# A change to a kernel

A Trainium2 kernel in raw Bass. Each change is traced through the code before it is run; then its result is given, and at the end why.

## The inputs

From the reference program:

~~~python
kernel_name = 'mk_gnn_ffn_d4_gnn_r8_fc1d30'
~~~

The reference program's inputs, by name, type and shape:

~~~text
x: float32 [512, 512]
src: int32 [8704]
dst: int32 [8704]
edge_attr_2: float32 [8704, 2]
edge_weight: float32 [8704]
L0_gnn_Wq: float32 [512, 512]
L0_gnn_bq: float32 [512]
L0_gnn_Wk: float32 [512, 512]
L0_gnn_bk: float32 [512]
L0_gnn_Wv: float32 [512, 512]
L0_gnn_bv: float32 [512]
L0_gnn_Wo: float32 [512, 512]
L0_gnn_bo: float32 [512]
L0_ffn_ln1_g: float32 [512]
L0_ffn_ln1_b: float32 [512]
L0_ffn_Wq: float32 [512, 512]
L0_ffn_bq: float32 [512]
L0_ffn_Wk: float32 [512, 512]
L0_ffn_bk: float32 [512]
L0_ffn_Wv: float32 [512, 512]
L0_ffn_bv: float32 [512]
L0_ffn_Wo: float32 [512, 512]
L0_ffn_bo: float32 [512]
L0_ffn_gate_W: float32 [512, 8]
L0_ffn_gate_b: float32 [8]
L0_ffn_W1: float32 [8, 512, 2048]
L0_ffn_b1: float32 [8, 2048]
L0_ffn_W2: float32 [8, 2048, 512]
L0_ffn_b2: float32 [8, 512]
L1_gnn_Wl: float32 [3, 512, 512]
L1_gnn_bl: float32 [3, 512]
L1_gnn_Wr: float32 [3, 512, 512]
L1_gnn_br: float32 [3, 512]
L1_gnn_We: float32 [3, 2, 512]
L1_gnn_att: float32 [3, 512]
L1_gnn_b_out: float32 [3, 512]
L1_gnn_gamma: float32 [3, 512]
L1_gnn_beta: float32 [3, 512]
L1_ffn_ln_g: float32 [512]
L1_ffn_ln_b: float32 [512]
L1_ffn_attn_w: float32 [512, 512]
L1_ffn_attn_b: float32 [512]
L1_ffn_gate_w: float32 [8, 512]
L1_ffn_fc1_w: float32 [8, 2048, 512]
L1_ffn_fc1_b: float32 [8, 2048]
L1_ffn_fc2_w: float32 [8, 512, 2048]
L1_ffn_fc2_b: float32 [8, 512]
L1_ffn_next_w: float32 [512, 512]
L1_ffn_next_b: float32 [512]
L2_gnn_weight: float32 [512, 512]
L2_gnn_bias: float32 [512]
L2_ffn_gate_w: float32 [512, 16]
L2_ffn_w1: float32 [16, 512, 256]
L2_ffn_b1: float32 [16, 256]
L2_ffn_w2: float32 [16, 256, 512]
L2_ffn_b2: float32 [16, 512]
L2_ffn_sw1: float32 [512, 256]
L2_ffn_sb1: float32 [256]
L2_ffn_sw2: float32 [256, 512]
L2_ffn_sb2: float32 [512]
L3_gnn_gate_W: float32 [512, 4]
L3_gnn_gate_b: float32 [4]
L3_gnn_Wl: float32 [4, 2, 512, 512]
L3_gnn_bl: float32 [4, 2, 512]
L3_gnn_Wr: float32 [4, 2, 512, 512]
L3_ffn_router_w: float32 [8, 512]
L3_ffn_w_gate: float32 [8, 512, 1024]
L3_ffn_w_up: float32 [8, 512, 1024]
L3_ffn_w_down: float32 [8, 1024, 512]
~~~

## The kernel

This version passes the check below. Parts that the changes do not touch are left out, as marked.

~~~python
from contextlib import ExitStack
import concourse.bass as bass
import numpy as np
from concourse import mybir
F32 = mybir.dt.float32
F16 = mybir.dt.float16
BF16 = mybir.dt.bfloat16
I32 = mybir.dt.int32
U32 = mybir.dt.uint32
F32R = mybir.dt.float32r
ALU = mybir.AluOpType
ACT = mybir.ActivationFunctionType
AX = mybir.AxisListType
P = 128
N = 512
D = 512
T = N // P
# ... lines 18 to 24 left out
EXPERTS = 8
NEG = -1e30
EPS = 1e-5
FAR = 2.0 ** 50
DEEP = 8
FAR_AHEAD = 16
ROW = D + 16
QUAD = 4
# ... lines 33 to 38 left out
        self.sem, self.base = sem, 0
    def at(self, n):
        return self.base + n
# ... lines 42 to 44 left out
class Chain:
    def __init__(self, eng, ticker):
        self.eng, self.t, self.n, self.loop = eng, ticker, 0, 0
    def link(self, ins):
        self.n += 1
        ins.then_inc(self.t.sem, 1)
        self.eng.wait_ge(self.t.sem, self.t.at(self.n) + self.loop)
    def close(self, total=None):
        self.t.base += self.n if total is None else total
def later(step, first):
    return not isinstance(step, int) or step >= first
# ... lines 56 to 59 left out
def sb(c, k, name, shape, dt=F32, side=None):
    k.uid += 1
    return c.enter_context(k.nc.sbuf_tensor(f"{name}_{k.uid}", shape, dt, side=side))
def signals(c, k, *names):
    new = len(names) - len(k.unused)
    own = [k.unused.pop() for _ in names[max(new, 0):]]
    for n in names[len(own):]:
        k.uid += 1
        own.append(Ticker(k.c.enter_context(k.nc.semaphore(f"{n}_{k.uid}"))))
    c.callback(k.unused.extend, own)
    return own
def done(*pairs):
    for ticker, n in pairs:
        ticker.base += n
# ... lines 74 to 109 left out
class EdgeSort:
# ... lines 111 to 124 left out
        self.slot_f, self.own = sb(c, k, "slot_f", [P, ET]), sb(c, k, "own", [P, EW * WORD])
        self.word = sb(c, k, "word", [P, EW])
    def vector(self, v):
        k, dst, ge, m, rank = self.k, self.dst, self.ge, self.m, self.rank
        off, n_b, tiles, end, slot_f, own = self.off, self.n_b, self.tiles, self.end, self.slot_f, self.own
        ch = Chain(v, k.dve_step)
# ... lines 131 to 185 left out
    def tensor(self, pe):
        k = self.k
        pe.wait_ge(k.counted.sem, k.counted.at(1))
        pe.matmul(k.ps[:, 7, 0:T], k.before[:], self.tot[:], start=True, stop=True)
        pe.matmul(k.ps[:, 7, T:2 * T], k.ones[:], self.tot[:], start=True, stop=True).then_inc(k.ranked.sem, 1)
# ... lines 191 to 210 left out
def split3(v, ch, parts, value, rest):
    ch.link(v.tensor_copy(parts[0], value))
    ch.link(v.tensor_tensor(rest, value, parts[0], ALU.subtract))
    ch.link(v.tensor_copy(parts[1], rest))
    ch.link(v.tensor_tensor(rest, rest, parts[1], ALU.subtract))
# ... lines 216 to 218 left out
        m = pe.matmul(k.ps[:, b, :], k.zero16[:, 0:P], k.zero16[:], start=True, stop=True)
    return m
class Adjacency:
# ... lines 222 to 232 stand in the diff
            parts = sb(c, k, "parts", [P, ET, 7], BF16)
            rest = sb(c, k, "rest", [P, ET, 2])
            oh_s, oh_d = [[sb(c, k, n, [P, N], BF16) for _ in range(self.AHEAD)] for n in ("oh_s", "oh_d")]
            stats, mv = sb(c, k, "stats", [P, T, 6]), sb(c, k, "mv", [P, T, 2])
            rstd = sb(c, k, "rstd", [P, T])
            with k.nc.Block() as block:
# ... lines 239 to 247 left out
                def _(v):
# ... lines 249 to 254 left out
                    def norm(i):
# ... lines 256 to 264 left out
                        elif n == T:
                            for t in range(T):
                                m = v.bn_aggr(mv[:, t, :], stats[:, t, :])
                            m.then_inc(self.stats.sem, 1)
                        elif n == T + 2:
                            v.wait_ge(self.root.sem, self.root.at(1))
                            ch.link(v.reciprocal(rstd[:], rstd[:]))
                        elif T + 3 <= n < 2 * T + 3:
                            t = n - T - 3
                            v.tensor_scalar(k.N[:, t, :], k.X[:, t, :], mv[:, t, 0:1], rstd[:, t:t + 1],
                                            ALU.subtract, ALU.mult).then_inc(self.normed.sem, 1)
                    for i in range(ET):
                        u = i % self.AHEAD
                        if i >= self.AHEAD:
                            v.wait_ge(k.mm.sem, k.mm.at(i - self.AHEAD + 1))
                        v.tensor_scalar(oh_s[u][:], k.ramp[:], k.drawn_src[:, i:i + 1], None, ALU.is_equal)
                        v.tensor_scalar(oh_d[u][:], k.ramp[:], k.drawn_dst[:, i:i + 1], None,
                                        ALU.is_equal).then_inc(k.ready.sem, 1)
# ... lines 283 to 285 left out
                def _(a):
                    a.wait_ge(self.stats.sem, self.stats.at(1))
                    a.activation(rstd[:], mv[:, :, 1], ACT.Sqrt, bias=k.eps[:, 0:1]).then_inc(self.root.sem, 1)
                    for f in range(T):
                        a.wait_ge(self.turned.sem, self.turned.at(f + 1))
                        a.activation(k.NT[:, f, :], k.ps[:, 1 + f % 3, :], ACT.Copy).then_inc(self.columns.sem, 1)
                @block.tensor
                def _(pe):
                    def turn(f):
                        if f == 0:
                            pe.wait_ge(self.normed.sem, self.normed.at(T))
                        if f == 3:
                            pe.wait_ge(self.columns.sem, self.columns.at(1))
# ... lines 299 to 301 left out
                        m.then_inc(self.turned.sem, 1)
                    clear_banks(pe, k, [0])
                    for i in range(ET):
# ... lines 305 to 312 left out
                        m.then_inc(k.mm.sem, 1)
                        if i >= ET - 16 and i % 4 == 0:
                            turn((i - ET + 16) // 4)
            done((k.mm, ET), (k.ready, ET), (k.slot[4], 16), (k.stored[0], 16 + 16 * len(self.empty)), (self.stats, 1), (self.root, 1),
                 (self.normed, T), (self.turned, T), (self.columns, T))
    def scalar(self, a):
# ... lines 319 to 331 stand in the diff
        v.tensor_copy(sums[:], k.ps[:, 0, 0:8 * T].rearrange("p (t c) -> p t c", t=T)).then_inc(self.summed.sem, 1)
        v.wait_ge(self.summed.sem, self.summed.at(1))
        v.tensor_scalar(k.inv_deg[:], sum_, 1.0, None, ALU.min)
# ... lines 335 to 354 stand in the diff
        for t in range(T):
# ... lines 356 to 362 stand in the diff
    nc = k.nc
    with ExitStack() as c:
        stats = sb(c, k, "stats", [P, T, 6])
        mv = sb(c, k, "mv", [P, T, 2])
        rstd = sb(c, k, "rstd", [P, T])
        with nc.Block() as block:
            if early is not None:
# ... lines 370 to 373 left out
            def _(v):
                ch = Chain(v, k.dve_step)
# ... lines 376 to 381 left out
                v.wait_ge(k.copied.sem, k.copied.at(1))
# ... lines 383 to 398 left out
                for f in (1, 3):
                    v.wait_ge(k.mm.sem, k.mm.at(f + 1))
# ... lines 401 to 403 left out
            def _(a):
                a.wait_ge(k.ready.sem, k.ready.at(1))
                a.activation(rstd[:], mv[:, :, 1], ACT.Sqrt, bias=k.eps[:, 0:1]).then_inc(k.copied.sem, 1)
                for f in (0, 2):
                    a.wait_ge(k.mm.sem, k.mm.at(f + 1))
# ... lines 409 to 419 left out
class Norm:
    def __init__(self, k, c, x, rows, cols, gain=None, gain_loaded=None):
        self.k, self.x, self.rows, self.cols, self.gain, self.gain_loaded = k, x, rows, cols, gain, gain_loaded
        self.stats, self.root, self.normed, self.turned, self.cols_v, self.cols_a = signals(
            c, k, "norm_stats", "norm_root", "normed_rows", "norm_turned", "norm_cols_v", "norm_cols_a")
        self.st, self.mv, self.rstd = sb(c, k, "stats", [P, T, 6]), sb(c, k, "mv", [P, T, 2]), sb(c, k, "rstd", [P, T])
    def vector(self, v):
        k, x, rows, mv, rstd, gain = self.k, self.x, self.rows, self.mv, self.rstd, self.gain
        ch = Chain(v, k.dve_step)
        for t in range(T):
            last = v.bn_stats(self.st[:, t, :], x[:, t, :])
        ch.link(last)
        for t in range(T):
            last = v.bn_aggr(mv[:, t, :], self.st[:, t, :])
        last.then_inc(self.stats.sem, 1)
        v.wait_ge(self.root.sem, self.root.at(1))
        ch.link(v.reciprocal(rstd[:], rstd[:]))
        steps = [lambda t: v.tensor_scalar(rows[:, t, :], x[:, t, :], mv[:, t, 0:1], rstd[:, t:t + 1],
                                           ALU.subtract, ALU.mult)]
        if gain:
            v.wait_ge(self.gain_loaded.sem, self.gain_loaded.at(32))
            steps += [lambda t: v.tensor_tensor(rows[:, t, :], rows[:, t, :], gain[0][:], ALU.mult),
                      lambda t: v.tensor_tensor(rows[:, t, :], rows[:, t, :], gain[1][:], ALU.add)]
        for step in steps[:-1]:
            for t in range(T):
                last = step(t)
            ch.link(last)
        for t in range(T):
            steps[-1](t).then_inc(self.normed.sem, 1)
        for f in (1, 3):
            v.wait_ge(self.turned.sem, self.turned.at(f + 1))
            v.tensor_copy(self.cols[:, f, :], k.ps[:, f, :]).then_inc(self.cols_v.sem, 1)
        ch.close()
    def scalar(self, a):
        k = self.k
        a.wait_ge(self.stats.sem, self.stats.at(1))
        a.activation(self.rstd[:], self.mv[:, :, 1], ACT.Sqrt, bias=k.eps[:, 0:1]).then_inc(self.root.sem, 1)
        for f in (0, 2):
            a.wait_ge(self.turned.sem, self.turned.at(f + 1))
            a.activation(self.cols[:, f, :], k.ps[:, f, :], ACT.Copy).then_inc(self.cols_a.sem, 1)
    def tensor(self, pe):
        k = self.k
        keep_busy(pe, k, 7, 9)
        for t in range(T):
            pe.wait_ge(self.normed.sem, self.normed.at(t + 1))
            for f in range(T):
                m = pe.transpose(k.ps[:, f, t * P:(t + 1) * P], self.rows[:, t, f * P:(f + 1) * P], k.ident[:])
                if t == T - 1:
                    m.then_inc(self.turned.sem, 1)
    def wait_cols(self, eng):
        eng.wait_ge(self.cols_v.sem, self.cols_v.at(2))
        eng.wait_ge(self.cols_a.sem, self.cols_a.at(2))
    def done(self):
        done((self.stats, 1), (self.root, 1), (self.normed, T), (self.turned, T), (self.cols_v, 2), (self.cols_a, 2))
def mm_rows(pe, k, bank, cols, w, start=True, stop=True):
    for t in range(T):
        for f in range(T):
            m = pe.matmul(k.ps[:, bank + t, :], cols[:, f, t * P:(t + 1) * P], w[:, f, :],
                          start=start and f == 0, stop=stop and f == T - 1)
    return m
def mm_cols(pe, k, bank, w, cols, start=True, stop=True):
# ... lines 481 to 485 left out
def attention(k, w, mask, base, out, more=None, counts=None, edges=None):
    nc = k.nc
    PAIRS = HEADS // 2
    STEPS = T * PAIRS
    with ExitStack() as c:
        W = [sb(c, k, f"w{j}", [P, T, D]) for j in range(4)]
# ... lines 492 to 494 left out
        E = sb(c, k, "e", [P, 4, 2, N])
        PT = sb(c, k, "pt", [P, 3, 2, N])
        mn, den = sb(c, k, "mn", [P, 4, 2]), sb(c, k, "den", [P, 4, 2])
        def weights(sp):
            for dst, src in ((bq[:], w["bq"]), (bk[:], w["bk"]), (bv[:], bcast(w["bv"])), (bo[:], bcast(w["bo"]))):
                sp.dma_start(dst, src).then_inc(k.loaded.sem, 16)
            for j, m in enumerate((w["Wq"], w["Wk"], w["Wv"], w["Wo"])):
                sp.dma_start(W[j][:], rows_of(m)).then_inc(k.slot[j].sem, 16)
            if more is not None:
                more(sp)
        if counts is not None:
            counts.run(edges, weights)
        else:
            layernorm(k, k.X, k.N, k.NT, early=weights)
        with nc.Block() as block:
            @block.tensor
# ... lines 511 to 518 stand in the diff
                        m.then_inc(k.mm.sem, 1)
                def values():
                    pe.wait_ge(k.slot[2].sem, k.slot[2].at(16))
                    for t in range(T):
                        pe.wait_ge(k.maxed.sem, k.maxed.at(t + 1))
                        for f in range(T):
                            m = pe.matmul(k.ps[:, 4 + t, :], k.NT[:, f, t * P:(t + 1) * P], W[2][:, f, :],
                                          start=(f == 0), stop=(f == T - 1))
                        m.then_inc(k.mm.sem, 1)
                def scores(n):
                    p, t = n // T, n % T
                    if n < 2:
                        pe.wait_ge(k.copied.sem, k.copied.at(2 * n + 2))
                    else:
                        pe.wait_ge(k.ready.sem, k.ready.at(2 * (n - 1)))
                    if t == 0:
                        pe.wait_ge(k.copied.sem, k.copied.at(p + 1))
# ... lines 536 to 540 left out
                def turn(n):
                    for e in range(2):
                        pe.wait_ge(k.probs.sem, k.probs.at(2 * n + e + 1))
                        if n:
                            pe.wait_ge(k.turned[e].sem, k.turned[e].at(n))
# ... lines 546 to 551 left out
                def weigh(n):
                    p, t = n // T, n % T
                    for e in range(2):
                        pe.wait_ge(k.turned[e].sem, k.turned[e].at(n + 1))
                    if n == 0:
                        pe.wait_ge(k.valued.sem, k.valued.at(T))
                    if t == 0 and p >= 2:
                        pe.wait_ge(k.heads.sem, k.heads.at(p - 1))
                    for m in range(T):
                        for e in range(2):
# ... lines 562 to 565 left out
                            if m == T - 1:
                                i.then_inc(k.av.sem, 1)
                def result(f):
                    pe.wait_ge(k.heads.sem, k.heads.at(f + 1))
# ... lines 570 to 572 left out
                    for t in range(T):
                        m = pe.matmul(k.ps[:, t, :], OT[:, f, t * P:(t + 1) * P], W[3][:, f, :],
                                      start=(f == 0), stop=(f == T - 1))
                        if f == T - 1:
# ... lines 577 to 584 stand in the diff
                scores(1)
                values()
                for n in range(2, STEPS + 3):
                    if n < STEPS:
# ... lines 589 to 597 left out
            def _(v):
# ... lines 599 to 609 left out
                def norm(n):
# ... lines 611 to 620 left out
                def heads_of(p):
                    v.wait_ge(k.av.sem, k.av.at(2 * T * (p + 1)))
                    v.tensor_copy(OT[:, p, :], k.ps[:, 6 + p % 2, :]).then_inc(k.heads.sem, 1)
# ... lines 624 to 626 left out
                for t in range(T):
                    v.wait_ge(k.mm.sem, k.mm.at(t + 1))
                    v.tensor_scalar(QT[:, t, :], k.ps[:, t, :], bq[:, t:t + 1], -HD ** -0.5, ALU.add, ALU.mult
                                    ).then_inc(k.copied.sem, 1)
# ... lines 631 to 648 left out
                for t in range(T):
                    v.wait_ge(k.mm.sem, k.mm.at(3 * T + t + 1))
# ... lines 651 to 653 left out
            def _(a):
# ... lines 655 to 657 left out
                for t in range(T):
                    a.wait_ge(k.mm.sem, k.mm.at(T + t + 1))
                    a.activation(KT[:, t, :], k.ps[:, T + t, :], ACT.Identity, bias=bk[:, t:t + 1]
                                 ).then_inc(k.maxed.sem, 1)
                for n in range(STEPS + 2):
# ... lines 663 to 668 left out
                    if n >= 2:
                        if n >= 5:
                            a.wait_ge(k.av.sem, k.av.at(2 * (n - 4)))
                        for e in range(2):
                            a.wait_ge(k.tp.sem, k.tp.at(2 * (n - 2) + e + 1))
                            a.activation(PT[:, (n - 2) % 3, e, :], k.ps[:, 4 + e, :],
                                         ACT.Copy).then_inc(k.turned[e].sem, 1)
# ... lines 676 to 680 left out
class Routing:
    def __init__(self, k, c, cols, gate, bias, width, how, choices):
        self.k, self.cols, self.gate, self.bias, self.width, self.how = k, cols, gate, bias, width, how
        self.choices = choices
        self.g = sb(c, k, "gate", [P, T, width])
        self.gb = sb(c, k, "gate_b", [P, width])
# ... lines 687 to 690 left out
        self.at = sb(c, k, "at", [P, T, 8], U32)
        self.atf = sb(c, k, "atf", [P, T, 8])
        self.masks = sb(c, k, "masks", [P, T, choices, 8])
        self.wt = sb(c, k, "wt", [P, T, choices])
    def sync(self, sp):
# ... lines 696 to 712 stand in the diff
                                               self.wt)
        ch = Chain(v, k.dve_step)
        if width < 8:
            ch.link(v.memset(lg[:], NEG))
        v.wait_ge(k.gate_turned.sem, k.gate_turned.at(1))
        logits = k.ps[:, bank, 0:T * 8].rearrange("p (t e) -> p t e", t=T)[:, :, 0:width]
        if self.bias is not None:
            ch.link(v.tensor_tensor(lg[:, :, 0:width], logits, self.gb[:].unsqueeze(1).to_broadcast([P, T, width]),
                                    ALU.add))
        else:
            ch.link(v.tensor_copy(lg[:, :, 0:width], logits))
# ... lines 724 to 746 left out
        else:
            v.tensor_tensor(sm[:], top[:, :, 1], top[:, :, 0], ALU.subtract).then_inc(k.gate_ready.sem, 1)
# ... lines 749 to 753 left out
    def scalar(self, a, bank=0):
        k = self.k
        a.wait_ge(k.gate_mm.sem, k.gate_mm.at(1))
        a.activation(self.logits_at[0:self.width, :], k.ps[0:self.width, bank, :], ACT.Copy).then_inc(k.gate_rows.sem, 1)
        a.wait_ge(k.gate_ready.sem, k.gate_ready.at(1))
        if self.how != "top2":
            a.activation(self.lg[:], self.lg[:], ACT.Exp).then_inc(k.gate_exped.sem, 1)
        else:
            a.activation(self.mx[:], self.sm[:], ACT.Exp).then_inc(k.gate_exped.sem, 1)
    def done(self):
        k = self.k
        done((k.gate_loaded, 32 if self.bias is not None else 16), (k.gate_mm, 1), (k.gate_rows, 1), (k.gate_turned, 1), (k.gate_ready, 1), (k.gate_exped, 1))
class RoutedFfn:
    def __init__(self, k, c, r, norm, granules, w, hidden, gated, spread, result, beside=None, spare=None, y=None):
        self.k, self.r, self.norm, self.granules, self.w, self.gated, self.beside = k, r, norm, granules, w, gated, beside
        self.rows, self.out = norm.rows, y
        self.summed, self.last_placed, self.last_turned, self.last_cols, self.last_added = signals(
            c, k, "rows_summed", "last_placed", "last_turned", "last_cols", "last_added")
        self.kept = [Ticker(k.c.enter_context(k.nc.semaphore(f"ffn_kept{granules}_{u}"))) for u in range(2)]
        self.spread, self.result = spread[0:granules * P, :], result[0:granules * P, :]
# ... lines 774 to 781 left out
        self.b1 = None if gated else [sb(c, k, "b1", [P, HT]) for _ in range(2)]
# ... lines 783 to 797 left out
        self.own, self.own_i = sb(c, k, "own", [P, G + 2]), sb(c, k, "own_i", [P, G + 2], I32)
# ... lines 799 to 821 left out
        for at, ticker in ((0, k.ffn_first[u]), (half, k.ffn_second[u])):
# ... lines 823 to 832 left out
    def counts(self):
# ... lines 834 to 959 left out
    def scalar(self, a):
        k, quads, ins = self.k, self.quads, self.ins
        self.norm.scalar(a)
        self.r.scalar(a)
        signal = k.ffn_act if self.gated else k.ffn_hidden
        def step(g):
            u = g % 2
            if g:
                a.wait_ge(k.ffn_out.sem, k.ffn_out.at(g))
            for q in range(quads):
                a.wait_ge(k.ffn_mm.sem, k.ffn_mm.at(quads * g + q + 1))
                if self.gated:
                    if q or g:
                        a.wait_ge(k.ffn_hidden.sem, k.ffn_hidden.at(quads * g + q))
                    a.activation(self.act[:], k.ps[:, 1 + (q * 2) % 4, :], ACT.Silu).then_inc(k.ffn_act.sem, 1)
                    if q == quads - 1:
                        a.wait_ge(k.ffn_out.sem, k.ffn_out.at(g + 1))
                        if g >= 2:
                            a.wait_ge(self.kept[u].sem, self.kept[u].at(16 * (g // 2)))
                        a.activation(self.y[u], k.ps[:, 5 + u, :], ACT.Copy).then_inc(k.ffn_y.sem, 1)
                else:
                    for s in range(T):
                        i = a.activation(self.hT[:, q * T + s, :], k.ps[:, 1 + q % 4, s * P:(s + 1) * P],
                                         ACT.Gelu_apprx_tanh, bias=self.b1[u][:, q * T + s:q * T + s + 1])
                    i.then_inc(k.ffn_hidden.sem, 1)
        def after(g):
            a.wait_ge(signal.sem, signal.at(quads * g))
            if self.gated:
                a.wait_ge(k.ffn_y.sem, k.ffn_y.at(g))
            n = self.granules - g
            if n:
                a.sem_inc(signal.sem, quads * n)
                if self.gated:
                    a.sem_inc(k.ffn_y.sem, n)
        self.walk(a, step, after)
# ... lines 995 to 1002 left out
        ch = Chain(v, k.dve_step)
# ... lines 1004 to 1009 left out
        n_e, before = k.ps[:, 2, 0:EXPERTS], k.ones[:, 0:EXPERTS]
# ... lines 1011 to 1032 left out
        ch = Chain(v, k.dve_step)
# ... lines 1034 to 1102 left out
        ch = Chain(v, k.dve_step)
# ... lines 1104 to 1151 left out
        last = gp.value_load(self.own_i[0:1, G + 1:G + 2], min_val=first, max_val=G - 1)
# ... lines 1153 to 1193 left out
class Gat:
# ... lines 1195 to 1224 left out
        self.W = [spare[:, u * T * D:(u + 1) * T * D].rearrange("p (f n) -> p f n", f=T) for u in range(2)]
# ... lines 1226 to 1232 left out
        self.part, self.wc = sb(c, k, "part", [P, QUAD]), sb(c, k, "wc", [P, 2])
# ... lines 1234 to 1257 left out
    def at(self, words, i, width):
        if i < T:
            return width * i
        x, s = words[i // WORD], 2 * (i % WORD) - {P: 0, D: 2}[width]
        return (x >> s if s > 0 else x << -s if s < 0 else x) & (width * (T - 1))
# ... lines 1263 to 1347 left out
    def tensor(self, pe):
        k = self.k
        for l in range(self.LAYERS):
            if l == 0:
                for t in range(T):
                    self.turn_rows(pe, 0, t)
                pe.wait_ge(self.dst_out.sem, self.dst_out.at(1))
                pe.transpose(k.psb[0:EA, 7, 0:P], self.dstb, k.identb[:]).then_inc(self.dst_turned.sem, 1)
            self.rows(pe, l)
            self.edge_products(pe, l)
            self.adjacency(pe, l, self.maxima(pe, l))
            self.aggregate(pe, l)
# ... lines 1360 to 1399 left out
    def edge_products(self, pe, l):
# ... lines 1401 to 1405 left out
        for quad in range(0, EA, QUAD):
# ... lines 1407 to 1417 left out
            for i in range(quad, quad + QUAD):
                if i < T:
                    pe.wait_ge(self.xr_parts.sem, self.xr_parts.at(T * l + i + 1))
                bank = k.ps[:, (i + T) % DEEP, :]
# ... lines 1422 to 1556 left out
        a.activation(low, total, ACT.Copy, scale=-1.0 / D)
        a.activation(mean, total, ACT.Copy, scale=1.0 / D).then_inc(self.x_stats.sem, 1)
# ... lines 1559 to 1561 left out
        a.activation(var, square, ACT.Copy, scale=1.0 / D).then_inc(self.x_stats.sem, 1)
# ... lines 1563 to 1576 left out
    def vector(self, v):
        k = self.k
        self.ch = ch = Chain(v, k.dve_step)
        for t in range(T):
            ch.link(v.bn_stats(self.st[:, t, :], k.X[:, t, :]))
            v.bn_aggr(self.mv[:, t, :], self.st[:, t, :]).then_inc(self.stats.sem, 1)
            if t:
                self.normalise(v, 0, t - 1, k.X)
        self.normalise(v, 0, T - 1, k.X)
        self.edges.unpack(v, ch)
        v.tensor_copy(self.dstb, k.dst_f[:]).then_inc(self.dst_out.sem, 1)
        v.tensor_scalar(self.dst_far[:], k.dst_f[:], -FAR, None, ALU.mult).then_inc(self.far.sem, 1)
        v.memset(self.XL[:, :, D + 1:ROW], 0.0)
        self.tables(v)
        for l in range(self.LAYERS):
            self.biases(v, l)
            self.edge_logits(v, l, self.source_rows(v, l))
            self.edge_weights(v, l)
            self.gather_up(v, l)
        ch.close()
# ... lines 1597 to 1602 left out
        k, ch = self.k, self.ch
# ... lines 1604 to 1620 left out
        k, ch = self.k, self.ch
# ... lines 1622 to 1632 left out
        k, ch = self.k, self.ch
# ... lines 1634 to 1648 left out
    def source_rows(self, v, l):
        k, ch = self.k, self.ch
# ... lines 1651 to 1659 left out
        for t in range(T):
            bank, parts = k.ps[:, t, :], [self.XP[:, q, t, :] for q in range(2)]
# ... lines 1662 to 1667 left out
    def edge_logits(self, v, l, words):
# ... lines 1669 to 1678 left out
        def linear(i):
            s = (i - QUAD - T) % FAR_AHEAD
            own = self.XL[:, :, D] if i == QUAD else self.G[:, s:s + QUAD, D]
# ... lines 1682 to 1720 left out
        k, ch, h = self.k, self.ch, EA // 2
# ... lines 1722 to 1756 left out
        k, ch = self.k, self.ch
# ... lines 1758 to 1773 left out
        k, ch, rows = self.k, self.ch, self.k.N[:, t, :]
# ... lines 1775 to 1790 left out
        last = v.bn_aggr(self.ahead.mv[:, t, :], self.ahead.st[:, t, :])
# ... lines 1792 to 1831 left out
class Positional:
    FF = 2048
    HT = FF // P
# ... lines 1835 to 1868 left out
def positional_ffn(k, c, x):
# ... lines 1870 to 1875 left out
    with ExitStack() as c:
# ... lines 1877 to 1881 left out
        XA, W = sb(c, k, "xa", [P, T, N]), sb(c, k, "w", [P, T, D])
        N2T = sb(c, k, "n2t", [P, T, D])
        b1, b2 = sb(c, k, "b1", [P, EXPERTS, HT]), sb(c, k, "b2", [P, PAIRS, D])
# ... lines 1885 to 2110 left out
def graph_conv(k, beside):
    nc = k.nc
    AHEAD = 12
    with ExitStack() as c:
# ... lines 2115 to 2118 left out
        W, bias = sb(c, k, "w", [P, T, D]), sb(c, k, "bias", [P, D])
# ... lines 2120 to 2254 left out
class ExpertChoice:
    E, CAP, FF = 16, 32, 256
    HT, GE = FF // P, P // CAP
    GROUPS = E // GE
    AHEAD = 3
    def __init__(self, k, c):
        E, CAP, FF, HT, GROUPS = self.E, self.CAP, self.FF, self.HT, self.GROUPS
# ... lines 2262 to 2265 left out
        self.b1, self.b2 = sb(c, k, "b1", [P, GROUPS, FF]), sb(c, k, "b2", [P, GROUPS, D])
# ... lines 2267 to 2287 left out
def expert_choice_ffn(k, x):
    nc = k.nc
    E, CAP, FF, HT, GE, GROUPS = x.E, x.CAP, x.FF, x.HT, x.GE, x.GROUPS
    with ExitStack() as c:
# ... lines 2292 to 2296 left out
        val, at, at_f = sb(c, k, "val", [E, CAP]), sb(c, k, "at", [E, CAP], U32), sb(c, k, "at_f", [E, CAP])
# ... lines 2298 to 2305 left out
        layernorm(k, k.X, k.N, k.NT, early=lambda sp: x.group(sp, 2))
        with nc.Block() as block:
# ... lines 2308 to 2401 left out
            def _(v):
# ... lines 2403 to 2444 left out
                for t in range(T):
                    v.wait_ge(k.av.sem, k.av.at(5 + t + 1))
# ... lines 2447 to 2449 left out
            def _(a):
                a.wait_ge(k.ready.sem, k.ready.at(1))
                a.activation(lg[:], lg[:], ACT.Exp).then_inc(k.copied.sem, 1)
                for s, n in enumerate((2, 4)):
                    a.wait_ge(k.av.sem, k.av.at(n))
                    a.activation(shT[:, s, :], k.ps[:, 4 + s, :], ACT.Gelu_apprx_tanh, bias=x.sb1[:, s:s + 1]
                                 ).then_inc(k.heads.sem, 1)
                for g in range(GROUPS + 1):
                    if g < GROUPS:
                        a.wait_ge(k.tp.sem, k.tp.at(g + 1))
                        if g >= 2:
                            a.wait_ge(k.mm.sem, k.mm.at(g - 1))
                        a.activation(tokT[g % 2][:].rearrange("p f n -> p (f n)"), k.ps[:, 4, :], ACT.Copy
                                     ).then_inc(k.turned[0].sem, 1)
                        a.wait_ge(k.maxed.sem, k.maxed.at(g + 1))
                        a.activation(h[g % 2][:], h[g % 2][:], ACT.Gelu_apprx_tanh).then_inc(k.exped.sem, 1)
                    if g:
# ... lines 2467 to 2469 left out
                        a.activation(hT[(g - 1) % 2][:].rearrange("p s n -> p (s n)"), k.ps[:, 7, 0:HT * P],
                                     ACT.Copy).then_inc(k.turned[1].sem, 1)
            @block.gpsimd
            def _(gp):
                gp.wait_ge(k.stored[0].sem, k.stored[0].at(16))
                gp.wait_ge(k.copied.sem, k.copied.at(2))
# ... lines 2476 to 2479 left out
        done((k.av, 5 + T), (k.ready, 3), (k.copied, 2), (k.mm, GROUPS), (k.maxed, GROUPS), (k.exped, GROUPS),
             (k.out, GROUPS), (k.probs, GROUPS), (k.tp, GROUPS), (k.hidden_turned, GROUPS), (k.turned[0], GROUPS),
             (k.turned[1], GROUPS), (k.heads, HT), (k.valued, 1), (k.stored[0], 16),
             *[(k.pool_slot[t], 16) for t in range(T)])
def sage(k):
    nc, i_ = k.nc, k.i
    E = 4
    with ExitStack() as c:
        r = Routing(k, c, k.NT, i_["L3_gnn_gate_W"], i_["L3_gnn_gate_b"], E, "gates", 2)
        masks, wt = r.masks, r.wt
# ... lines 2490 to 2496 stand in the diff
        def weights(sp, e, u):
            for q, m in enumerate((i_["L3_gnn_Wl"], i_["L3_gnn_Wr"])):
                for l in range(2):
                    sp.dma_start(W[u][2 * l + q][:], m[bass.ds(e, 1), l].rearrange(
# ... lines 2501 to 2503 left out
            sp.dma_start(b1[u][:], i_["sage_b1"][bass.ds(e, 1), :].to_broadcast([P, D])
                         ).then_inc(k.slot[u].sem, 16)
        def loads(sp):
            r.sync(sp)
# ... lines 2508 to 2514 stand in the diff
                    step(u, u, 0)
                with eng.Fori(1, E // 2) as j:
                    for u in range(2):
                        step(j * 2 + u, u, j)
            @block.sync
            def _(sp):
                loads(sp)
                for e in range(2, E):
                    sp.wait_ge(k.heads.sem, k.heads.at(e - 1))
                    weights(sp, e, e % 2)
# ... lines 2525 to 2573 stand in the diff
                        a.activation(H1[:, t, :], k.ps[:, t, :], ACT.Relu, bias=b0[u][:, t:t + 1]
                                     ).then_inc(k.copied.sem, 1)
                walk(a, step)
# ... lines 2577 to 2583 stand in the diff
                    ch.link(v.scalar_tensor_tensor(wE[:, t, :], masks[:, t, 1, :], wt[:, t, 1:2], wE[:, t, :],
                                                   ALU.mult, ALU.add))
# ... lines 2586 to 2610 stand in the diff
    with ExitStack() as c:
        k = Kernel(nc, i, c)
        (k.loaded, k.mm, k.ready, k.copied, k.maxed, k.exped, k.probs, k.tp, k.av, k.heads, k.out,
         k.dve_step, k.pool_step, k.valued) = [Ticker(c.enter_context(nc.semaphore(n))) for n in (
             "loaded", "mm", "ready", "copied", "maxed", "exped", "probs", "tp", "av", "heads", "out",
             "dve_step", "pool_step", "valued")]
        k.slot = [Ticker(c.enter_context(nc.semaphore(f"slot{j}"))) for j in range(6)]
        k.pool_slot = [Ticker(c.enter_context(nc.semaphore(f"pool_slot{j}"))) for j in range(FAR_AHEAD)]
        k.turned = [Ticker(c.enter_context(nc.semaphore(f"turned{j}"))) for j in range(2)]
# ... lines 2620 to 2626 left out
        k.gain_loaded = Ticker(c.enter_context(nc.semaphore("gain_loaded")))
# ... lines 2628 to 2631 left out
        k.ffn_first, k.ffn_second, k.ffn_third, k.ffn_tok = [
            [Ticker(c.enter_context(nc.semaphore(f"{n}{u}"))) for u in range(2)] for n in (
                "ffn_first", "ffn_second", "ffn_third", "ffn_tok")]
        k.ffn_back = [[Ticker(c.enter_context(nc.semaphore(f"ffn_back{q}{t}"))) for t in range(T)] for q in range(2)]
        k.emptied, k.ffn_sent = [Ticker(c.enter_context(nc.semaphore(n))) for n in ("emptied", "ffn_sent")]
# ... lines 2637 to 2643 stand in the diff
        k.node_i, k.node_f = sb(c, k, "node_i", [P, T], I32), sb(c, k, "node_f", [P, T])
        k.src_i, k.own = sb(c, k, "src_i", [P, EA], I32), sb(c, k, "own", [P, EA], I32)
        k.words = sb(c, k, "words", [P, EW], I32)
# ... lines 2647 to 2649 left out
        k.inv_deg, k.has_out = sb(c, k, "inv_deg", [P, T]), sb(c, k, "has_out", [P, T])
# ... lines 2651 to 2659 left out
        spread, result = [nc.dram_tensor(n, (G3 * P, D), F32).ap() for n in ("spread_d", "result_d")]
        cp = c.enter_context(ExitStack())
        with ExitStack() as ce:
# ... lines 2663 to 2665 left out
            k.drawn_ea = sb(cs, k, "drawn_ea", [P, ET, 2], side="right")
            k.drawn_ew = sb(cs, k, "drawn_ew", [P, ET], side="right")
            k.ramp_i = k.N[:, 0, :].bitcast(I32)
# ... lines 2669 to 2675 stand in the diff
                                             bk=i["g_bk"], bv=i["L0_gnn_bv"], bo=i["L0_gnn_bo"]), k.no_edge, k.X, k.X, counts=counts, edges=edges)
            with ExitStack() as c1:
                O = sb(c1, k, "O", [P, T, D])
# ... lines 2679 to 2685 left out
                with ExitStack() as c2:
                    norm = Norm(k, c2, O, k.N, k.NT, gb, k.gain_loaded)
# ... lines 2688 to 2704 left out
        ffn = RoutedFfn(k, c, r3, Norm(k, c, k.X, k.N, k.NT), G3,
                        dict(Wg=i["L3_ffn_w_gate"], Wu=i["L3_ffn_w_up"], Wd=i["L3_ffn_w_down"]), 1024, True,
                        spread, result, y=y)
        ffn.run()
def kernel(**inputs):
# ... lines 2710 to 2712 left out
    def columns(v, tiles):
        return np.ascontiguousarray(np.swapaxes(v.reshape(*v.shape[:-1], tiles, P), -1, -2))
    def turned(w):
# ... lines 2716 to 2739 left out
~~~

## The check

Each version is built for the chip and then run in the instruction-level simulator with its race detector on. The run must end, and the outputs must be finite and agree with the reference within bounds. A version can fail by a data race, a semaphore race, a deadlock, NaN or inf, wrong values, a read of memory that it has not written, or a refusal by the build. The simulator fills memory that was never written with NaN and refuses most reads of bytes that still belong to an earlier tile.

## Change 1, to the kernel above

~~~diff
--- before.py
+++ after.py
@@ -222,11 +222,9 @@
     AHEAD = 4
     def __init__(self, k, c, empty):
         self.k, self.empty = k, empty
-        (self.summed, self.copied, self.spread, self.diagonal, self.stats, self.root, self.normed, self.turned,
-         self.columns) = signals(c, k, "sums_out", "counts_out", "degrees_spread", "diagonal", "early_stats",
-                                 "early_root", "early_rows", "early_turned", "early_columns")
+        self.summed, self.copied, self.stats, self.root, self.normed, self.turned, self.columns = signals(
+            c, k, "sums_out", "counts_out", "early_stats", "early_root", "early_rows", "early_turned", "early_columns")
         self.sums, self.inv = sb(c, k, "sums", [P, T, 8]), sb(c, k, "inv", [P, T])
-        self.diag = sb(c, k, "diag", [P, T, P])
     def run(self, edges, early):
         k = self.k
         with ExitStack() as c:
@@ -319,13 +317,6 @@
         k = self.k
         for t in range(T):
             a.activation(k.C[:, t, :], k.ps[:, T + t, :], ACT.Copy).then_inc(self.copied.sem, 1)
-    def tensor(self, pe):
-        k = self.k
-        pe.wait_ge(self.copied.sem, self.copied.at(T))
-        pe.wait_ge(self.spread.sem, self.spread.at(1))
-        for t in range(T):
-            m = pe.matmul(k.ps[:, 7, t * P:(t + 1) * P], k.ones[:], self.diag[:, t, :], start=True, stop=True)
-        m.then_inc(self.diagonal.sem, 1)
     def degrees(self, v, ch):
         k, sums, inv = self.k, self.sums, self.inv
         sum_ = sums[:, :, 6]
@@ -335,20 +326,13 @@
         ch.link(v.tensor_scalar(inv[:], sum_, 1.0, None, ALU.max))
         ch.link(v.reciprocal(inv[:], inv[:]))
         ch.link(v.tensor_tensor(k.inv_deg[:], k.inv_deg[:], inv[:], ALU.mult))
-        for t in range(T):
-            last = v.tensor_scalar(self.diag[:, t, :], k.ident[:], k.inv_deg[:, t:t + 1], None, ALU.mult)
-        last.then_inc(self.spread.sem, 1)
     def means(self, v, ch):
         k, sums, inv = self.k, self.sums, self.inv
         mean = k.ea[:, 0:T, :]
         v.wait_ge(self.copied.sem, self.copied.at(T))
-        v.wait_ge(self.diagonal.sem, self.diagonal.at(1))
         for t in range(T):
-            last = v.tensor_tensor(k.Cn[:, t, :], k.C[:, t, :], k.ps[:, 7, :], ALU.mult)
-        last.then_inc(self.summed.sem, 1)
-        for t in range(T):
-            v.tensor_scalar(k.no_edge[:, t, :], k.C[:, t, :], 0.0, -NEG, ALU.is_equal, ALU.mult)
-        ch.link(v.tensor_reduce(k.has_out[:], k.C[:], AX.X, ALU.max))
+            v.tensor_scalar(k.no_edge[:, t, :], k.C[:, t, :].bitcast(F32), 0.0, -NEG, ALU.is_equal, ALU.mult)
+        ch.link(v.tensor_reduce(k.has_out[:], k.C[:].bitcast(F32), AX.X, ALU.max))
         ch.link(v.tensor_scalar(k.has_out[:], k.has_out[:], 0.0, None, ALU.is_gt))
         ch.link(v.tensor_tensor(mean, sums[:, :, 0:2], sums[:, :, 2:4], ALU.add))
         ch.link(v.tensor_tensor(mean, mean, sums[:, :, 4:6], ALU.add))
@@ -356,7 +340,7 @@
             last = v.tensor_scalar(k.ea[:, t, :], k.ea[:, t, :], inv[:, t:t + 1], None, ALU.mult)
         ch.link(last)
     def done(self):
-        done((self.summed, 2), (self.copied, T), (self.spread, 1), (self.diagonal, 1))
+        done((self.summed, 1), (self.copied, T))
 def keep_busy(pe, k, bank, n):
     clear_banks(pe, k, [bank] * n)
 def layernorm(k, x, rows, cols, gain=None, relu=False, early=None, gain_loaded=None):
@@ -511,8 +495,10 @@
             def _(pe):
                 def columns(bank, w):
                     for t in range(T):
-                        if counts is not None and bank + t in (0, 7):
-                            pe.wait_ge(counts.summed.sem, counts.summed.at(1 + (bank + t) // 7))
+                        if counts is not None and bank + t == 0:
+                            pe.wait_ge(counts.summed.sem, counts.summed.at(1))
+                        if counts is not None and bank + t >= T:
+                            pe.wait_ge(counts.copied.sem, counts.copied.at(bank + t - T + 1))
                         for f in range(T):
                             m = pe.matmul(k.ps[:, bank + t, :], w[:, f, t * P:(t + 1) * P], k.NT[:, f, :],
                                           start=(f == 0), stop=(f == T - 1))
@@ -577,8 +563,6 @@
                             m.then_inc(k.mm.sem, 1)
                 pe.wait_ge(k.slot[0].sem, k.slot[0].at(16))
                 columns(0, W[0])
-                if counts is not None:
-                    counts.tensor(pe)
                 pe.wait_ge(k.slot[1].sem, k.slot[1].at(16))
                 columns(4, W[1])
                 scores(0)
@@ -696,17 +680,22 @@
         sp.dma_start(self.g[:], rows_of(self.gate)).then_inc(self.k.gate_loaded.sem, 16)
         if self.bias is not None:
             sp.dma_start(self.gb[:], bcast(self.bias)).then_inc(self.k.gate_loaded.sem, 16)
-    def tensor(self, pe, bank=0):
+    def products(self, pe, bank=0):
         k, width = self.k, self.width
         pe.wait_ge(k.gate_loaded.sem, k.gate_loaded.at(32 if self.bias is not None else 16))
         for f in range(T):
             m = pe.matmul(k.ps[0:width, bank, :], self.g[:, f, :], self.cols[:, f, :], start=(f == 0), stop=(f == T - 1))
         m.then_inc(k.gate_mm.sem, 1)
+    def turns(self, pe, bank=0):
+        k, width = self.k, self.width
         pe.wait_ge(k.gate_rows.sem, k.gate_rows.at(1))
         for t in range(T):
             m = pe.transpose(k.ps[:, bank, t * 8:t * 8 + width], self.logits_at[0:width, t * P:(t + 1) * P],
                              k.ident[0:width, 0:width])
         m.then_inc(k.gate_turned.sem, 1)
+    def tensor(self, pe, bank=0):
+        self.products(pe, bank)
+        self.turns(pe, bank)
     def vector(self, v, bank=0, chosen=None):
         k, width, how, choices = self.k, self.width, self.how, self.choices
         lg, mx, sm, top, at, atf, masks, wt = (self.lg, self.mx, self.sm, self.top, self.at, self.atf, self.masks,
@@ -2490,7 +2479,8 @@
         r.logits_at = sb(c, k, "logits_at", [P, N])
         wE = sb(c, k, "wE", [P, T, 8])
         A0 = sb(c, k, "A0", [P, T, N])
-        H1, PR, o = [sb(c, k, n, [P, T, D]) for n in ("H1", "PR", "o")]
+        H1, o = [sb(c, k, n, [P, T, D]) for n in ("H1", "o")]
+        hi, lo = [sb(c, k, n, [P, T, D], F32R) for n in ("hi", "lo")]
         W = [[sb(c, k, "w", [P, T, D]) for _ in range(4)] for _ in range(2)]
         b0 = [sb(c, k, "b0", [P, T]) for _ in range(2)]
         b1 = [sb(c, k, "b1", [P, D]) for _ in range(2)]
@@ -2508,7 +2498,9 @@
             for u in range(2):
                 weights(sp, u, u)
         norm = Norm(k, c, k.X, k.N, k.NT)
-        neighbors, meant, emptied = signals(c, k, "neighbors", "meant", "sage_emptied")
+        diag, inv_row = sb(c, k, "diag", [P, T, P]), sb(c, k, "inv_row", [P, N])
+        neighbors, meant, emptied, parted, spread, rowed, inverse = signals(
+            c, k, "neighbors", "meant", "sage_emptied", "rows_parted", "degrees_spread", "degrees_rowed", "inverse_row")
         with nc.Block() as block:
             def walk(eng, step):
                 for u in range(2):
@@ -2525,49 +2517,76 @@
             @block.tensor
             def _(pe):
                 norm.tensor(pe)
-                for t in range(T):
+                norm.wait_cols(pe)
+                r.products(pe, 7)
+                pe.wait_ge(spread.sem, spread.at(1))
+                for t in range(T):
+                    m = pe.matmul(k.ps[:, T, t * P:(t + 1) * P], k.ones[:], diag[:, t, :], start=True, stop=True)
+                m.then_inc(rowed.sem, 1)
+                def own(u, t, start):
                     for f in range(T):
-                        m = pe.matmul(k.ps[:, T + t, :], k.N[:, f, t * P:(t + 1) * P], k.Cn[:, f, :], start=(f == 0),
-                                      stop=(f == T - 1))
-                    m.then_inc(neighbors.sem, 1)
-                norm.wait_cols(pe)
-                r.tensor(pe, 3)
+                        pe.matmul(k.ps[:, t, :], W[u][1][:, f, t * P:(t + 1) * P], k.NT[:, f, :],
+                                  start=(start and f == 0), stop=False)
+                def means():
+                    for t in range(T):
+                        if t == 0:
+                            pe.wait_ge(parted.sem, parted.at(T))
+                            pe.wait_ge(inverse.sem, inverse.at(1))
+                        if t == T - 1:
+                            pe.wait_ge(meant.sem, meant.at(1))
+                        for part in (hi, lo):
+                            for s in range(T):
+                                m = pe.matmul(k.ps[:, T + t % 3, :], part[:, s, t * P:(t + 1) * P], k.C[:, s, :],
+                                              start=(part is hi and s == 0), stop=(part is lo and s == T - 1))
+                        m.then_inc(neighbors.sem, 1)
                 def step(e, u, j):
                     pe.wait_ge(k.slot[u].sem, k.slot[u].at(96) + j * 96)
                     if not later(e, 1):
-                        pe.wait_ge(meant.sem, meant.at(T))
+                        own(u, 0, True)
+                        r.turns(pe, 7)
+                        for t in range(1, T):
+                            own(u, t, True)
+                        means()
                     for t in range(T):
                         if later(e, 1):
                             pe.wait_ge(emptied.sem, emptied.at(t + 1) + (e - 1) * T)
+                            own(u, t, True)
+                        for f in range(T):
+                            if not later(e, 1) and t == 0:
+                                pe.wait_ge(meant.sem, meant.at(f + 1))
+                            m = pe.matmul(k.ps[:, t, :], W[u][0][:, f, t * P:(t + 1) * P], A0[:, f, :],
+                                          start=False, stop=(f == T - 1))
+                        m.then_inc(k.mm.sem, 1)
+                    if later(e, 1):
+                        pe.wait_ge(k.heads.sem, k.heads.at(1) + (e - 1))
+                    for t in range(T):
                         if not later(e, 1) and t == T - 1:
                             pe.wait_ge(k.gate_ready.sem, k.gate_ready.at(1))
-                        for w, x in ((W[u][0], A0), (W[u][1], k.NT)):
-                            for f in range(T):
-                                m = pe.matmul(k.ps[:, t, :], w[:, f, t * P:(t + 1) * P], x[:, f, :],
-                                              start=(f == 0 and x is A0), stop=(f == T - 1 and x is not A0))
-                        m.then_inc(k.mm.sem, 1)
-                    for t in range(T):
                         for f in range(T):
                             if t == 0:
                                 pe.wait_ge(k.copied.sem, k.copied.at(f + 1) + e * T)
                             m = pe.matmul(k.ps[:, T + t, :], H1[:, f, t * P:(t + 1) * P], W[u][2][:, f, :],
                                           start=(f == 0), stop=(f == T - 1))
                         m.then_inc(k.tp.sem, 1)
-                    mm_rows(pe, k, 0, H1, W[u][3], stop=False)
+                    for t in range(T):
+                        for f in range(T):
+                            m = pe.matmul(k.ps[:, t, :], H1[:, f, t * P:(t + 1) * P], W[u][3][:, f, :],
+                                          start=(f == 0), stop=(f == T - 1))
+                        m.then_inc(k.av.sem, 1)
                     pe.wait_ge(k.ready.sem, k.ready.at(1) + e)
                     for t in range(T):
-                        for s in range(T):
-                            m = pe.matmul(k.ps[:, t, :], k.Cn[:, s, t * P:(t + 1) * P], PR[:, s, :],
-                                          start=False, stop=(s == T - 1))
+                        for part in (hi, lo):
+                            for s in range(T):
+                                m = pe.matmul(k.ps[:, T + t, :], k.C[:, s, t * P:(t + 1) * P], part[:, s, :],
+                                              start=(part is hi and s == 0), stop=(part is lo and s == T - 1))
                         m.then_inc(k.out.sem, 1)
                 walk(pe, step)
             @block.scalar
             def _(a):
                 norm.scalar(a)
-                for t in range(T):
-                    a.wait_ge(neighbors.sem, neighbors.at(t + 1))
-                    a.activation(A0[:, t, :], k.ps[:, T + t, :], ACT.Copy).then_inc(meant.sem, 1)
-                r.scalar(a, 3)
+                a.wait_ge(rowed.sem, rowed.at(1))
+                a.activation(inv_row[:], k.ps[:, T, :], ACT.Copy).then_inc(inverse.sem, 1)
+                r.scalar(a, 7)
                 def step(e, u, j):
                     for t in range(T):
                         a.wait_ge(k.mm.sem, k.mm.at(t + 1) + e * T)
@@ -2577,7 +2596,23 @@
             @block.vector
             def _(v):
                 norm.vector(v)
-                r.vector(v, 3)
+                ch = Chain(v, k.dve_step)
+                for t in range(T):
+                    last = v.tensor_scalar(diag[:, t, :], k.ident[:], k.inv_deg[:, t:t + 1], None, ALU.mult)
+                last.then_inc(spread.sem, 1)
+                for t in range(T):
+                    last = v.tensor_copy(hi[:, t, :], k.N[:, t, :])
+                ch.link(last)
+                for t in range(T):
+                    v.tensor_tensor(lo[:, t, :], k.N[:, t, :], hi[:, t, :].bitcast(F32), ALU.subtract
+                                    ).then_inc(parted.sem, 1)
+                v.wait_ge(inverse.sem, inverse.at(1))
+                for t in range(T):
+                    v.wait_ge(neighbors.sem, neighbors.at(t + 1))
+                    v.tensor_tensor(A0[:, t, :], k.ps[:, T + t % 3, :], inv_row[:], ALU.mult
+                                    ).then_inc(meant.sem, 1)
+                ch.close()
+                r.vector(v, 7)
                 ch = Chain(v, k.dve_step)
                 for t in range(T):
                     ch.link(v.tensor_scalar(wE[:, t, :], masks[:, t, 0, :], wt[:, t, 0:1], None, ALU.mult))
@@ -2586,25 +2621,30 @@
                 ch.close()
                 ch = Chain(v, k.dve_step)
                 def step(e, u, j):
-                    ch.n, ch.loop = T * u, j * (2 * T)
+                    ch.n, ch.loop = 3 * T * u, j * (6 * T)
                     for t in range(T):
                         v.wait_ge(k.tp.sem, k.tp.at(t + 1) + e * T)
-                        m = v.tensor_copy(PR[:, t, :], k.ps[:, T + t, :])
+                        ch.link(v.tensor_copy(hi[:, t, :], k.ps[:, T + t, :]))
+                        m = v.tensor_tensor(lo[:, t, :], k.ps[:, T + t, :], hi[:, t, :].bitcast(F32), ALU.subtract)
                     m.then_inc(k.ready.sem, 1)
                     for t in range(T):
+                        v.wait_ge(k.av.sem, k.av.at(t + 1) + e * T)
+                        v.tensor_tensor(o[:, t, :], k.ps[:, t, :], b1[u][:], ALU.add).then_inc(emptied.sem, 1)
+                    v.wait_ge(emptied.sem, emptied.at(T) + e * T)
+                    for t in range(T):
                         v.wait_ge(k.out.sem, k.out.at(t + 1) + e * T)
-                        v.tensor_tensor(o[:, t, :], k.ps[:, t, :], b1[u][:], ALU.add).then_inc(emptied.sem, 1)
-                        v.wait_ge(emptied.sem, emptied.at(t + 1) + e * T)
+                        ch.link(v.scalar_tensor_tensor(o[:, t, :], k.ps[:, T + t, :], k.inv_deg[:, t:t + 1],
+                                                       o[:, t, :], ALU.mult, ALU.add))
                         ch.link(v.tensor_scalar(o[:, t, :], o[:, t, :], 0.0, wE[:, t, bass.ds(e, 1)],
                                                 ALU.max, ALU.mult))
                         m = v.tensor_tensor(k.X[:, t, :], k.X[:, t, :], o[:, t, :], ALU.add)
                     m.then_inc(k.heads.sem, 1)
                     v.wait_ge(k.heads.sem, k.heads.at(1) + e)
                 walk(v, step)
-                ch.close(T * E)
+                ch.close(3 * T * E)
         norm.done()
         r.done()
-        done((neighbors, T), (meant, T), (emptied, T * E))
+        done((neighbors, T), (meant, T), (emptied, T * E), (parted, T), (k.av, T * E), (spread, 1), (rowed, 1), (inverse, 1))
         done((k.heads, E), (k.slot[0], 48 * E), (k.slot[1], 48 * E), (k.mm, T * E), (k.copied, T * E), (k.ready, E),
              (k.tp, T * E), (k.out, T * E))
 def program(nc, i, y):
@@ -2637,7 +2677,8 @@
         k.stored = [Ticker(c.enter_context(nc.semaphore(f"stored{j}"))) for j in range(2)]
         k.ps = c.enter_context(nc.psum_tensor("ps", [P, 8, 512], F32))
         k.psb = k.ps[:].bitcast(BF16)
-        k.X, k.N, k.NT, k.Cn = [sb(c, k, n, [P, T, D]) for n in ("X", "N", "NT", "Cn")]
+        k.X, k.N, k.NT = [sb(c, k, n, [P, T, D]) for n in ("X", "N", "NT")]
+        k.C = sb(c, k, "C", [P, T, N], F32R)
         k.ident, k.ones, k.before = [sb(c, k, n, [P, P]) for n in ("ident", "ones", "before")]
         k.identb, k.onesb, k.beforeb = [sb(c, k, n, [P, P], BF16) for n in ("identb", "onesb", "beforeb")]
         k.zrow, k.ramp_f, k.ramp = sb(c, k, "zrow", [P, N]), sb(c, k, "ramp_f", [P, N]), sb(c, k, "ramp", [P, N], F16)
@@ -2669,7 +2710,7 @@
             edges = EdgeSort(k, ce, cs)
             r0 = Routing(k, ce, k.NT, i["L0_ffn_gate_W"], i["L0_ffn_gate_b"], EXPERTS, "top1", 1)
             with ExitStack() as c0:
-                k.C, k.no_edge = [sb(c0, k, n, [P, T, D]) for n in ("C", "no_edge")]
+                k.no_edge = sb(c0, k, "no_edge", [P, T, N])
                 constants(k, edges)
                 counts = Adjacency(k, c0, [result[g * P:(g + 1) * P, :] for g in range(EXPERTS - 1, G3)])
                 attention(k, dict(Wq=i["L0_gnn_Wq"], Wk=i["L0_gnn_Wk"], Wv=i["L0_gnn_Wv"], Wo=i["L0_gnn_Wo"], bq=i["g_bq"],
~~~

### Trace

1. Hunks in order.
- Adjacency init: 11 signals become 7, and `diag` (2 KiB per partition) goes.
- Adjacency.tensor is removed: it held the bank 7 product, the `spread` wait and the `diagonal` increment.
- `degrees` drops the diag writes. `means` drops the `Cn` writes and reads `k.C` through bitcast.
- `done`: summed 1, copied T.
- Attention `columns`: waits become summed 1 at bank 0 and copied 1..4 at banks 4..7. The `counts.tensor(pe)` call goes.
- Routing.tensor is split into `products` and `turns`.
- sage tiles: `PR` out; `hi`, `lo` (F32R), `diag`, `inv_row` in; four more signals.
- sage PE, ACT and DVE bodies are rewritten over banks 0..7. The chain goes to 3T links per expert, and `done` gets new entries.
- Program: `Cn` out; `k.C` becomes global F32R; `no_edge` stays in c0.

2. Attention banks. Does removing the old `copied.at(T)` wait leave banks 4..7 open? `columns(4, W[1])` at t=0..3 has `bank + t` = 4,5,6,7 and waits copied 1,2,3,4. Adjacency.scalar reads `k.ps[:, T + t, :]`, the same bank, with the t+1-th increment. Bank 0 waits summed 1, set by the copy of `sums`. Banks 4..7 are each guarded singly. Bank 7 no longer has a DVE reader in `means`. Closed.

3. Removed signals. The waits on `spread`, `diagonal` and `summed` at 2 all leave with their increments. `summed` is incremented once and done as 1; `copied` T times and done as T. The other five are done in `run`. Counts agree.

4. `k.C` as F32R. The writer is the ACT Copy from PSUM into `k.C[:, t, :]`, all four t. In attention, DVE reads it as F32 after `copied.at(T)`. Counts are small integers, so rounding leaves them unchanged. A global allocation keeps the bytes alive until sage. Whether an unprinted line names `k.Cn` is not visible; every printed use is replaced.

5. Space. `Cn` to `C` is 8 KiB for 8 KiB; c0 loses 8+2. sage gains 8 (`hi` and `lo` for `PR`) + 2 + 2 = 12 KiB. Its main tiles are W 64, five of 8 = 40, logits_at 2, b1 4, diag and inv_row 4: about 114 KiB. With 32 KiB of globals that is 146, plus constants. The full total cannot be formed, but it stands well below about 208 KiB.

6. sage prologue, banks. Norm transposes use banks 0..3; `norm.wait_cols(pe)` waits for both evacuators. `r.products(pe, 7)` writes bank 7 after keep_busy on the same queue. The ones product fills bank 4 after `spread`. ACT copies bank 4 to `inv_row`, increments `inverse`, then reads bank 7 and increments gate_rows. `r.turns(pe, 7)` waits gate_rows. No engine reads a bank being written.

7. `means`. t=0 is bank 4, after `parted` 4 and `inverse` 1, so ACT has left it. t=1 is bank 5, t=2 bank 6. t=3 is T + 3%3 = bank 4 again, with `meant.at(1)`, set by the DVE product that read bank 4. The pending logits stay in bank 7. Closed.

8. Can the prologue deadlock? PE needs `spread` (DVE after norm.vector, which needs only root and turned). ACT needs `rowed`, which PE gives before any ACT-dependent wait of the new part. PE then needs gate_rows (given), parted (given), and meant 1, which needs neighbors 1 and inverse. ACT halts at gate_ready until DVE finishes all four A0 tiles and enters r.vector, whose gate_turned was issued before `means`. PE issues its mm increments without needing ACT, then waits copied, which comes after gate_exped. No cycle.

9. Is `k.N` landed before DVE copies it to `hi`? The last norm steps increment `normed` without a link. DVE then waits `turned` at 4, and PE gave that only after `normed.at(T)`. So the DVE writes are complete. `hi` is linked before `lo`, and each `lo` increments `parted`; all hi tiles precede. Closed.

10. Open accumulation groups. `own(u, t, start)` opens groups in banks 0..3 with stop=False; the A0 products continue with start=False. In between PE writes banks 7, 4, 5 and 6. By the Trainium skill's PSUM page a first matmul clears bits in its own bank only, so the partial sums in 0..3 survive. For e≥1 each bank has own then A0 directly. Both products are present once.

11. Values of A0. lhsT is `part[:, s, t*P..]` (node, feature) and rhs is `k.C[:, s, :]` (node, destination): feature by destination. `inv_row` is ones.T @ diag, so column t*P+j holds the inverse degree of that destination on every partition. The result is the old Cn product with the factor moved out. `hi` plus `lo` carries the value; a residual of rounding is kept.

12. Expert step 0. The A0 product at t=0 waits meant 1..4. H1@W2 writes banks 4..7: bank 4 is free after meant 4; bank 7 after gate_ready, which DVE raises after reading the logits. H1@W3 writes banks 0..3, whose ACT readers are covered by `copied` 1..4 at t=0. DVE reads bank 4+t after tp t+1, and PE rewrites it only after `ready` 1, on the last `lo`, which follows both readers of every tile. The `out` groups start afresh at `part is hi and s == 0`.

13. Steps e=1, 2, 3. e=1: emptied at t+1+0 frees bank t, heads 1 frees banks 4..7 (its DVE add follows every linked read of them). e=2: emptied t+1+4, heads 2. e=3: emptied t+1+8, heads 3. H1 is rewritten after mm of e, later in PE order than all H1 reads of e-1; the skill gives matmuls in-order completion. `hi` and `lo` are rewritten after DVE has waited `out` of e-1, the last reads.

14. Weights and DVE data. The sync queue waits heads e-1 before loading W[e%2]: e=2 waits heads 1, when expert 0's last read of W, b0 and b1 is past. `o` is written, emptied at T+4e is waited, and the in-place scalar_tensor_tensor is linked before the max, which is linked before the add. The next `o` write follows the heads wait.

15. Chain arithmetic. Links per step: 4 (hi) + 4 + 4 = 12 = 3T. u=1 sets n=12; j=1,u=0 sets loop 24, first wait 25 with 24 already counted; the last is e=3 at 12+12+24=48 = `close(3*T*E)`. The earlier small chain closes with one link before r.vector opens its own. Counts match.

16. Final bases: neighbors 4, meant 4, emptied 16, parted 4, av 16, spread, rowed, inverse 1 each, heads 4, ready 4, tp and out 16. Each equals its increments.

17. Operand rules. `lo` reads one PSUM input and one SBUF; the scalar_tensor_tensor reads PSUM, the inv_deg pointer and `o`, so only one tensor from PSUM. F32R matmuls pair F32R with F32R, both produced by rounding writes, into an fp32 PSUM bank of 512 columns. `products` and `turns` in sequence equal the old `tensor`, so other callers are unchanged.

18. Weighing. No fault is found. The riskiest new access is bank 4's reuse in `means` at t=3, closed by `pe.wait_ge(meant.sem, meant.at(1))`; next is bank 7 under the logits, closed by the gate_ready wait. Unprinted uses of `Cn`, and the builder's treatment of F32R, are the residual doubt. The forecast is that the version passes.

Verdict before the run: it passes the check (chance of passing: 85 in 100).

### Result

The version passed the check.

## Why change 1 passed

A near version failed with a data race:

~~~text
PsumBankConflict: PSUM bank conflict (core 0): PE WRITE(ps) and the earlier DVE READ(ps) both use PSUM bank 4, partitions 0-31, and nothing orders them: the earlier instruction is DVE instruction #2425 and engine PE is only synchronized with DVE instructions through #2424.
[cut]
~~~

From that version to this one:

~~~diff
--- before.py
+++ after.py
@@ -2558,4 +2558,6 @@
                                           start=False, stop=(f == T - 1))
                         m.then_inc(k.mm.sem, 1)
+                    if later(e, 1):
+                        pe.wait_ge(k.heads.sem, k.heads.at(1) + (e - 1))
                     for t in range(T):
                         if not later(e, 1) and t == T - 1:
~~~

The easiest place to break was the reuse of banks 4..7 between experts. The change puts the `out` sums there, and DVE reads them with `scalar_tensor_tensor(o[:, t, :], k.ps[:, T + t, :], ...)`. The increment of `emptied` comes earlier, on the add that reads bank t, so it frees only banks 0..3. For the next expert the H1 product writes `k.ps[:, T + t, :]`. Without further waits PE has only `slot`, `emptied` and `copied`. `slot` reports a weight load that follows at most the `heads` increment of the expert before the previous one, and `copied` comes from ACT, which does not wait for those DVE reads.

The kept line is `pe.wait_ge(k.heads.sem, k.heads.at(1) + (e - 1))`: 1, 2, 3 for e=1, 2, 3. `heads` is incremented by the last add into `k.X`, after all four linked reads of banks 4..7.

The near version differs only in lacking this wait. Its message reports a PE write and an earlier DVE read in bank 4, with PE synchronized through #2424 but not #2425. Likely #2425 is the `scalar_tensor_tensor` at t=0 and the write is the next expert's first H1 product; the message does not name them. The message states the deciding rule, that accesses by two engines to one bank must be ordered. The Trainium skill's PSUM page says the same by bank and quadrant.

The trace in hindsight. The forecast was right. Step 13 decided it: it gave `emptied` banks 0..3 and `heads` banks 4..7, which is the protection the near version lacked. Step 18 ranked the `meant.at(1)` wait as riskiest and did not name the `heads` wait, though step 13 had closed it.

Step 1 is false in "11 signals become 7": the removed lines list nine names, so 9 become 7. The 7 is right, and step 3's counts hold.

Step 5 formed only a partial space total, which leaves out the constants, and not every allocation is printed. Step 4 left unprinted uses of `Cn` open. The pass settles that the build accepts the space and the F32R operands, and that no needed use of `Cn` remained. It settles nothing about the chip.

To carry over. When a change moves an accumulation to other PSUM banks and moves the increment that announced them free, list the last reader of each bank and check that the next round's first write waits on an increment carried by that reader or by a later compute or drain instruction of its engine.
